# A change to a kernel

A Trainium2 kernel in raw Bass. Each change is traced through the code before it is run; then its result is given, and at the end why.

## The inputs

The reference program's inputs, by name, type and shape:

~~~text
L0_attn_x: float32 [16, 1024, 256]
L0_attn_q_w: float32 [256, 256]
L0_attn_q_b: float32 [256]
L0_attn_k_w: float32 [256, 256]
L0_attn_k_b: float32 [256]
L0_attn_v_w: float32 [256, 256]
L0_attn_v_b: float32 [256]
L0_attn_o_w: float32 [256, 256]
L0_attn_o_b: float32 [256]
L0_ffn_w_gate: float32 [704, 256]
L0_ffn_w_up: float32 [704, 256]
L0_ffn_w_down: float32 [256, 704]
L0_c: float32 [16, 256]
L0_wmod: float32 [256, 1536]
~~~

## The kernel

This version passes the check below. Parts that the changes do not touch are left out, as marked.

~~~python
import itertools
import math
from contextlib import ExitStack
import concourse.bass as bass
from concourse import mybir
ALU = mybir.AluOpType
ACT = mybir.ActivationFunctionType
AX = mybir.AxisListType
F32 = mybir.dt.float32
BF16 = mybir.dt.bfloat16
I32 = mybir.dt.int32
U32 = mybir.dt.uint32
P = 128
BANK = 512
B, S, D = 16, 1024, 256
H, HD = 16, 16
G = 4
NG = H // G
T = S // P
C = D // P
FF = 704
FH = FF // 2
GU = 2 * FF // P
FC = -(-FF // P)
BLOCK = 16
EPS = 1e-5
SPLIT = 6 * HD
KS = SPLIT + 6
KT = KS + 3
Q_PARTS = (0, 0, 0, 1, 1, 2)
K_PARTS = (0, 1, 2, 0, 1, 0)
VW = HD + 1
# ... lines 33 to 37 left out
PART_SLOT = (0, 1, 2, 0)
P_SLOTS = 3
NPAIR = T // 2
STEPS = [(kt, c) for c in range(2) for kt in range((c + 1) * T // 2)]
NS = len(STEPS)
# ... lines 43 to 63 left out
        self.bank, self.before, self.holder = {}, {}, {}
    def add(self, engine, event, cost, due, *after, lag=0.06, ring=None, takes=None, lock=None, banks=0, holder=None):
        self.jobs[engine, event] = (cost, due, [a for a in after if a], lag, ring, takes, lock, banks)
        if banks:
            self.holder[event] = holder or (self.RINGS[ring][1], event)
    def settle(self):
        jobs, done, free = self.jobs, {}, {e: 0.0 for e in self.order}
# ... lines 71 to 147 left out
        self.done = done
        self.rings = filled
        return self
def plan():
    p = Plan()
    L = 240.0
    def pe(event, cost, due, *after, ring, on, takes_cost, then=(), lock=None, banks=1):
# ... lines 155 to 169 stand in the diff
        last = None
        for u in range(4):
# ... lines 172 to 187 left out
    def maxima(b, at):
        n, last = 0, ("PE", ("S", b - 1, NG - 1, NT - 1))
        for g in range(NG):
            for j, (qt, _, heads) in enumerate(TILES):
# ... lines 192 to 198 stand in the diff
                n += heads * w
            old = ("MT", b, g - 1) if g else ("MT", b - 1, NG - 1)
# ... lines 201 to 226 left out
            normalise(b, g, due)
    def normalise(b, g, due):
# ... lines 229 to 247 stand in the diff
        for r in range(NPAIR):
            pe(("O", b, r), 1.75, at + 2.0 + r, ("POOL", ("MUL", b, 0)), ("POOL", ("MUL", b, 1)), ("POOL", ("WG", b)),
# ... lines 250 to 252 left out
        for r in range(NPAIR):
# ... lines 254 to 260 stand in the diff
            p.add("POOL", ("XQ", b, r), 2.6, due + 6, ("DVE", ("XQ", b, r)), takes="Q")
            pe(("XT", b, r), 0.55, due + 8, ("POOL", ("XQ", b, r)), ("PE", ("UP", *tile(2 * r - 3))),
               ring="A", on="ACT", takes_cost=0.59)
            for t in (2 * r, 2 * r + 1):
# ... lines 265 to 272 left out
                p.add("DVE", ("HR", b, t), 1.75, late + 4, ("DVE", ("UP", b, t)), ("DVE", ("HQ", *tile(t - 1))))
                p.add("DVE", ("HQ", b, t), 3.15, late + 6, ("DVE", ("HR", b, t)), ring="Q")
                p.add("POOL", ("HQ", b, t), 3.4, late + 8, ("DVE", ("HQ", b, t)), takes="Q")
                for k in range(2):
                    pe(("HT", b, t, k), 0.55 if k == 0 else 0.3, late + 12, ("POOL", ("HQ", b, t)),
                       ("PE", ("HT", b, t, 0)) if k else None, ("PE", ("DN", *tile(t - 2))), ring="A", on="ACT",
                       takes_cost=0.59 if k == 0 else 0.38)
                pe(("DN", b, t), 2.75, late + 14, ("ACT", ("HT", b, t, 1)), ("PE", ("DN", *tile(t - 1))), ring="D", on="DVE",
# ... lines 281 to 286 stand in the diff
        attention(b, b * L)
# ... lines 288 to 297 stand in the diff
    start_slope = 2.0 ** (-8.0 / H)
# ... lines 299 to 301 left out
    with ExitStack() as ctx:
        def sb(name, shape, dt=F32):
            return ctx.enter_context(nc.sbuf_tensor(name, shape, dt))
        def sem(name):
            return ctx.enter_context(nc.semaphore(name))
        banks = ctx.enter_context(nc.psum_tensor("banks", [P, Plan.BANKS * BANK], F32))
        qa = [sb(f"qa{g}", [P, G, S], BF16) for g in range(NG)]
        ka = [sb(f"ka{g}", [P, G, S], BF16) for g in range(NG)]
        arena = sb("arena", [P, P_SLOTS * G * BANK])
# ... lines 311 to 313 left out
        xa = sb("xa", [P, T, D])
# ... lines 315 to 317 left out
        featT = sb("featT", [P, C, S])
# ... lines 319 to 332 left out
        wqT, wkT, wvT, woT, wog = (sb(n, [P, C, D]) for n in ("wqT", "wkT", "wvT", "woT", "wog"))
        wguT = sb("wguT", [P, C, 2 * FF])
        wdT = sb("wdT", [P, FC, D])
        bqc, bkc = sb("bqc", [P, C]), sb("bkc", [P, C])
        bv_row, bo_row = sb("bv_row", [P, D]), sb("bo_row", [P, D])
        modc = sb("modc", [P, 2 * C, B])
        mask = sb("mask", [P, S], BF16)
        maskT = sb("maskT", [P, P], BF16)
        ident, identb = sb("ident", [P, P]), sb("identb", [P, P], BF16)
        stats = sb("stats", [P, T, 6])
        mv, rs = ([sb(f"{n}{k}", shape) for k in range(2)] for n, shape in (("mv", [P, T, 2]), ("rs", [P, T])))
# ... lines 344 to 347 left out
        topT = [sb(f"topT{n}", [3 * G * T, P], BF16) for n in range(2)]
# ... lines 349 to 356 stand in the diff
        csT = arena[:, D:D + C * B].rearrange("p (c n) -> p c n", c=C)
        mod = arena[0:B, 2 * D:8 * D].rearrange("p (a f) -> p a f", a=6)
        gate_abs = arena[0:B, 8 * D:9 * D]
        slope_row = xb[0][0:1, 0:8 * H].rearrange("p (a n) -> p a n", a=8)
# ... lines 361 to 368 stand in the diff
        o_free = sem("o_free")
        sums_in, rsums_ready, rsums_out, rsumT_in = sem("sums_in"), sem("rsums_ready"), sem("rsums_out"), sem("rsumT_in")
        outputs_in, normal = sem("outputs_in"), sem("normal")
        va_ready = sem("va_ready")
        x_in, ga_in, ffn_rows_in = sem("x_in"), sem("ga_in"), sem("ffn_rows_in")
        xr_in = [sem(f"xr_in{r}") for r in range(NPAIR)]
        stored = [sem(f"stored{r}") for r in range(NPAIR)]
        xn_ready = sem("xn_ready")
# ... lines 377 to 384 left out
        w_in = [sem(f"w_in{n}") for n in range(5)]
        pool_set, mask_set, ident_set, tiny_set, slope_in, cs_ready = (
# ... lines 387 to 393 stand in the diff
        def bank(event):
            first, number = PLAN.bank[event]
            return banks[:, first * BANK:(first + number) * BANK]
        in_a, in_d, in_q = NUMBER["A"], NUMBER["D"], NUMBER["Q"]
        block = ctx.enter_context(nc.Block())
        @block.sync
        def _(sp):
            sp.dma_start(c_sb[:, :], cond).then_inc(w_in[0], 16)
# ... lines 402 to 431 stand in the diff
                kind, b = e[0], e[1]
# ... lines 433 to 440 left out
                elif kind == "XIN":
                    r = e[2]
# ... lines 443 to 449 stand in the diff
                    sp.wait_ge(x2_done, b * T + 2 * r + 2)
# ... lines 451 to 454 left out
                elif kind == "MOVE":
# ... lines 456 to 463 left out
                    for r, part in enumerate(order):
                        sp.dma_start(dst[r * HD:(r + 1) * HD, :, :], src[half:half + 64, part, :]).then_inc(part_in[u, g], 16)
                elif kind == "TOP":
# ... lines 467 to 472 stand in the diff
                    sp.wait_ge(o_free, 2 * n + 2)
                    if kind == "DEN":
                        if n:
                            sp.wait_ge(rsums_ready, n)
                        sp.dma_start(sums[:, :], oT[HD:P:P // G, :]).then_inc(sums_in, 16)
# ... lines 478 to 483 stand in the diff
                                         oT[P // G * h:P // G * h + HD, :]).then_inc(outputs_in, 16)
# ... lines 485 to 504 left out
        def _(pe):
            def open_setup(e):
                if e in SETUP_A and SETUP_A.index(e) >= 2:
                    pe.wait_ge(a_free, SETUP_A.index(e) - 1)
                if e in SETUP_D and SETUP_D.index(e) >= 2:
                    pe.wait_ge(d_free, SETUP_D.index(e) - 1)
                return setup_bank(e)
            def open_banks(e, a=(), d=()):
                for sem, number, setup, read in ((a_free, in_a, SETUP_A, a), (d_free, in_d, SETUP_D, d)):
                    before = [number.get(o, 0) if o else len(setup) for o in PLAN.before[e]]
                    done = max(before + [number[r] for r in read])
                    if done:
                        pe.wait_ge(sem, done)
                copied = [(o[1] * NG + o[2]) * 2 + o[3] + 1 for o in PLAN.before[e] if o and o[0] == "CO"]
                if copied:
# ... lines 520 to 570 stand in the diff
                    if kind == "T":
# ... lines 572 to 604 left out
                    elif kind == "S":
# ... lines 606 to 608 left out
                        ps = open_banks(e)
# ... lines 610 to 615 stand in the diff
                                      start=True, stop=False, skip_group_check=True)
# ... lines 617 to 639 left out
                    elif kind == "U":
# ... lines 641 to 644 left out
                        for c in range(C):
# ... lines 646 to 653 stand in the diff
                                mm = pe.matmul(ps[:, t * D:(t + 1) * D], featT[:, c, (4 * half + t) * P:(4 * half + t + 1) * P],
# ... lines 655 to 668 left out
                    elif kind == "XT":
# ... lines 670 to 677 left out
                        mm.then_inc(a_full, 1)
                    elif kind in ("GA", "UP"):
# ... lines 680 to 686 stand in the diff
                            mm.then_inc(a_full, 1)
# ... lines 688 to 695 left out
                    elif kind == "HT":
# ... lines 697 to 699 left out
                        for j in range(4 if k == 0 else FC - 4):
                            mm = pe.transpose(ps[:, j * P:(j + 1) * P], hid[t % 2][:, (4 * k + j) * P:(4 * k + j + 1) * P],
                                              ident[:, :])
# ... lines 703 to 749 stand in the diff
                    if kind == "CO":
# ... lines 751 to 753 left out
                        if n:
                            act.wait_ge(outputs_in, 64 * n)
# ... lines 756 to 761 stand in the diff
                        _, _, g, s, j = e
                        _, w = span(s)
# ... lines 764 to 769 stand in the diff
                        nc.scalar.activation(probs[:, s % P_SLOTS, j * heads:(j + 1) * heads, 0:w],
                                             ps[:, 0:heads * w].rearrange("p (h q) -> p h q", h=heads), ACT.Exp).then_inc(a_free, 1)
# ... lines 772 to 776 left out
                    elif kind == "U":
# ... lines 778 to 781 left out
                        act.wait_ge(a_full, full)
# ... lines 783 to 788 stand in the diff
                    elif kind == "GA":
# ... lines 790 to 792 left out
                    elif kind == "HT":
                        _, _, t, k = e
                        nch = 4 if k == 0 else FC - 4
                        act.wait_ge(a_full, full)
                        nc.scalar.copy(hqT[t % 2][:, 4 * k:4 * k + nch, :],
# ... lines 798 to 806 stand in the diff
        def _(pool):
            nc.gpsimd.memset(ident[:, :], 0.0).then_inc(mask_set, 1)
# ... lines 809 to 812 left out
            for m in (ident, identb):
                nc.gpsimd.affine_select(out=m[:, :], in_=m[:, :], compare_op=ALU.not_equal, fill=1.0, base=0,
                                        pattern=[[-1, P]], channel_multiplier=1).then_inc(ident_set, 1)
            nc.gpsimd.affine_select(out=mask[:, S - P:S], in_=mask[:, S - P:S], compare_op=ALU.is_ge, fill=MASKED, base=0,
# ... lines 817 to 835 stand in the diff
                    for g in (0, 1):
# ... lines 837 to 850 left out
            def run():
                for e in PLAN.order["POOL"]:
# ... lines 853 to 855 left out
                    elif kind == "OB":
# ... lines 857 to 862 stand in the diff
                            pool.wait_ge(d_full, in_d["O", b - 1, NPAIR - 1])
# ... lines 864 to 895 left out
        def _(dve):
            steps = itertools.count(1)
            def step(ins):
                ins.then_inc(vector_step, 1)
                dve.wait_ge(vector_step, next(steps))
            def rsqrt(k):
                var, y = mv[k][:, :, 1], rs[k][:, :]
                v, a = ve[:, :], tn[:, :]
                step(nc.vector.tensor_scalar(v, var, EPS, None, ALU.add))
                step(nc.vector.tensor_scalar(y.bitcast(I32), v.bitcast(I32), -0.5, RSQRT_GUESS, ALU.mult, ALU.add))
                for _ in range(3):
                    step(nc.vector.tensor_tensor(a, y, y, ALU.mult))
                    step(nc.vector.scalar_tensor_tensor(out=a, in0=a, scalar=-0.5, in1=v, op0=ALU.mult, op1=ALU.mult))
                    step(nc.vector.scalar_tensor_tensor(out=y, in0=a, scalar=1.5, in1=y, op0=ALU.add, op1=ALU.mult))
            def moments(k, src, t0, n):
                for t in range(t0, t0 + n):
                    ins = nc.vector.bn_stats(stats[:, t, :], src[:, t, :])
                step(ins)
# ... lines 914 to 919 stand in the diff
                step(nc.vector.tensor_reduce(am, blocks(src), AX.X, ALU.max, apply_absolute_value=True))
# ... lines 921 to 929 left out
            def quantise(tile, n):
                nb = n // BLOCK
                m, am, sc, iv = tm[0][:, 0:n], amax["H"][:, 0:nb], scales["H"][0][:, 0:nb], inv["H"][:, 0:nb]
                block_scales(tile, am, sc, iv)
                step(round_to_grid(tile, iv, m))
                step(nc.vector.tensor_tensor(tile, tile, m, ALU.subtract))
                return nc.vector.tensor_tensor(blocks(tile), blocks(tile), spread(sc), ALU.mult)
            def run():
                for e in PLAN.order["DVE"]:
# ... lines 939 to 977 left out
                    elif kind == "N1":
                        dve.wait_ge(x_in, b * 16 + 16)
                        moments(0, xa, 4 * e[2], 4)
# ... lines 981 to 994 stand in the diff
                            ins = nc.vector.tensor_tensor(va[:, t + j, :, 0:HD], ps[:, j, :, :],
# ... lines 996 to 1063 left out
            nc.vector.memset(slope_row[:, 6, 0:6:2], 1.0)
            step(nc.vector.memset(slope_row[:, 7, 1:6:2], 1.0))
# ... lines 1066 to 1084 stand in the diff
                step(nc.vector.tensor_scalar(gate_abs, gate_abs, 0.25, None, ALU.max))
                step(nc.vector.tensor_scalar(mod[:, k, :], mod[:, k, :], 0.0, 2.0, ALU.is_ge, ALU.mult))
# ... lines 1087 to 1110 stand in the diff
    return float(np.float32(v))
def bf16(v):
# ... lines 1113 to 1143 left out
~~~

## The check

Each version is built for the chip and then run in the instruction-level simulator with its race detector on. The run must end, and the outputs must be finite and agree with the reference within bounds. A version can fail by a data race, a semaphore race, a deadlock, NaN or inf, wrong values, a read of memory that it has not written, or a refusal by the build. The simulator fills memory that was never written with NaN and refuses most reads of bytes that still belong to an earlier tile.

## Change 1, to the kernel above

~~~diff
--- before.py
+++ after.py
@@ -155,15 +155,14 @@
         p.add("PE", event, cost, due, *after, lag=0.22, ring=ring, lock=lock, banks=banks)
         p.add(on, event, takes_cost, due, ("PE", event), *then, takes=ring)
     def projections(b, at):
-        early = b == 0
         if b:
             p.add("SP", ("XA", b), 0.7, at, ("POOL", ("SPL", b - 1, 3)), lag=7.0)
-        for h in range(2):
-            p.add("DVE", ("N1", b, h), 2.4, at + 0.05 * L, ("SP", ("XA", b)) if b else None,
-                  ("DVE", ("N3", b - 1, 1)) if b else None, ("DVE", ("N1", b, 0)) if h else None)
-        p.add("DVE", ("N2", b), 2.2, at + 0.06 * L, ("DVE", ("N1", b, 1)))
-        for h in range(2):
-            p.add("DVE", ("N3", b, h), 1.75, at + 0.07 * L + h, ("DVE", ("N2", b)), ("DVE", ("N3", b, 0)) if h else None)
+            for h in range(2):
+                p.add("DVE", ("N1", b, h), 2.4, at + 0.05 * L, ("SP", ("XA", b)), ("DVE", ("N3", b - 1, 1)),
+                      ("DVE", ("N1", b, 0)) if h else None)
+            p.add("DVE", ("N2", b), 2.2, at + 0.06 * L, ("DVE", ("N1", b, 1)))
+            for h in range(2):
+                p.add("DVE", ("N3", b, h), 1.75, at + 0.07 * L + h, ("DVE", ("N2", b)), ("DVE", ("N3", b, 0)) if h else None)
         for c in range(C):
             for hf in range(2):
                 pe(("TR", b, c, hf), 0.5, at + 0.08 * L + c, ("DVE", ("N3", b, 1)), ("PE", ("V", b - 1, 1)), ring="A", on="ACT", takes_cost=0.8)
@@ -192,7 +191,8 @@
                 w = (qt + 1) * P
                 due = at + L * n / (NG * sum(h * (q + 1) * P for q, _, h in TILES)) - 30.0
                 pe(("S", b, g, j), 0.65 if qt == 0 else heads * (cols(w) + 0.11) if w <= BANK else cols(BANK) + cols(w - BANK), due, last,
-                   *((("SP", ("MOVE", b, u, g)) for u in (2 * (g // 2), 2 * (g // 2) + 1)) if j == 0 else ()),
+                   *([("SP", ("MOVE", b, u, g)) for u in (2 * (g // 2), 2 * (g // 2) + 1)]
+                     + [("DVE", ("QROW", b, g)), ("ACT", ("KROW", b, g))] if j == 0 else ()),
                    ring="D", on="DVE", takes_cost=(0.2 if w <= BANK else 0.33) + 1.042e-3 * w * heads, banks=-(-heads * tile_pitch(heads, w) // BANK),
                    then=(("DVE", ("SM", b, g - 1) if g else ("SM", b - 1, NG - 1)),) if j == 0 else ())
                 last = ("PE", ("S", b, g, j))
@@ -229,19 +229,32 @@
         old = (b, g - 1) if g else (b - 1, NG - 1)
         done = [("ACT", ("CO", b, g, c)) for c in range(2)]
         p.add("SP", ("DEN", b, g), 0.7, due, *done, ("DVE", ("RD", *old)), lag=4.0)
-        p.add("SP", ("NUM", b, g), 2.6, due + 1, *done, ("PE", ("O", b - 1, NPAIR - 1)), lag=7.0)
+        p.add("SP", ("NUM", b, g), 2.6, due + 1, *done, ("PE", ("O", b - 1, NPAIR - 1)), ("PE", ("WT", 0, GU // 2)), lag=7.0)
         p.add("DVE", ("RD", b, g), 0.4, due, ("SP", ("DEN", b, g)), ("SP", ("RDW", *old)))
         p.add("SP", ("RDW", b, g), 0.7, due, ("DVE", ("RD", b, g)), ("SP", ("RBC", *old)), lag=6.0)
         p.add("SP", ("RBC", b, g), 0.7, due, ("SP", ("RDW", b, g)), ("POOL", ("MUL", b, g // 2 - 1) if g >= 2 else ("MUL", b - 1, C - 1)), lag=7.0)
         if g % 2:
             p.add("POOL", ("MUL", b, g // 2), 2.4, due + 10.0, *((("SP", (k, b, n)) for n in (g - 1, g) for k in ("NUM", "RBC"))))
+    def weights():
+        for n in range(GU // 2 + 1):
+            p.add("DVE", ("WQ", 0, n), 5.1, 60.0 + 16.0 * n, ("DVE", ("WQ", 0, n - 1)), ring=None)
+            pe(("WT", 0, n), 1.1, 66.0 + 16.0 * n, ("DVE", ("WQ", 0, n)), ("PE", ("WT", 0, n - 1)), ring="A", on="ACT", takes_cost=0.6)
+        p.add("SP", ("DOWN", 0), 0.7, 120.0, ("PE", ("WT", 0, 3)), ("DVE", ("WQ", 0, GU // 2)), lag=5.0)
+        for m in range(C):
+            p.add("DVE", ("WQ", 0, GU // 2 + 1 + m), 6.3, 160.0 + 16.0 * m, ("SP", ("DOWN", 0)), ("DVE", ("WQ", 0, GU // 2 + m)))
+            for k in range(2):
+                pe(("WD", 0, m, k), 0.8, 166.0 + 16.0 * m, ("DVE", ("WQ", 0, GU // 2 + 1 + m)), ("PE", ("WD", 0, m, 0)) if k else ("PE", ("WD", 0, m - 1, 1)),
+                   ring="A", on="ACT", takes_cost=0.6)
+        for g in range(NG):
+            p.add("DVE", ("QROW", 0, g), 2.8, -30.0 + 20.0 * g, ("DVE", ("QROW", 0, g - 1)))
+            p.add("ACT", ("KROW", 0, g), 3.6, -30.0 + 20.0 * g, ("ACT", ("KROW", 0, g - 1)))
     def residual(b, at):
         p.add("SP", ("GROW", b), 0.7, at, ("POOL", ("WG", b - 1)), lag=3.0)
         p.add("POOL", ("OB", b), 0.75, at + 10.0, ("SP", ("GROW", b)), ("POOL", ("FOLD", b - 1, NPAIR - 1)))
         p.add("POOL", ("WG", b), 1.3, at + 12.0, ("POOL", ("OB", b)), ("PE", ("O", b - 1, NPAIR - 1)))
         p.add("SP", ("FROW", b), 0.7, at + L, ("POOL", ("RES", b - 1, T - 1)), lag=3.0)
         for r in range(NPAIR):
-            p.add("SP", ("XIN", b, r), 0.7, at + L * (r + 2) / NPAIR, ("SP", ("OUT", b - 1, r)), lag=3.0)
+            p.add("SP", ("XIN", b, r), 0.7, at + L * (r + 2) / NPAIR, ("SP", ("OUT", b - 1, r)) if b else ("PE", ("WD", 0, C - 1, 1)), lag=3.0)
             p.add("POOL", ("FOLD", b, r), 1.3, at + L * (r + 2) / NPAIR, ("SP", ("XIN", b, r)), ("POOL", ("OB", b)),
                   ("POOL", ("FOLD", b, r - 1)) if r else None)
     def feed_forward(b, at):
@@ -254,7 +267,7 @@
             due = first + r * every
             pair = lambda n: (b, r + n) if r + n >= 0 else (b - 1, r + n + NPAIR)
             tile = lambda t: (b, t) if t >= 0 else (b - 1, t + T)
-            p.add("DVE", ("LN", b, r), 2.6, due, ("DVE", ("LR", b)), ("SP", ("FROW", b)), ("PE", ("XT", *pair(-2))),
+            p.add("DVE", ("LN", b, r), 2.6, due, ("DVE", ("LR", b)), ("ACT", ("WT", 0, GU // 2)), ("ACT", ("WD", 0, C - 1, 1)), ("SP", ("FROW", b)), ("PE", ("XT", *pair(-2))),
                   ("DVE", ("HQ", *tile(2 * r - 3))))
             p.add("DVE", ("XR", b, r), 1.35, due + 2, ("DVE", ("LN", b, r)), ("DVE", ("XQ", *pair(-1))))
             p.add("DVE", ("XQ", b, r), 2.75, due + 4, ("DVE", ("XR", b, r)), ring="Q")
@@ -281,6 +294,7 @@
                    takes_cost=0.47, then=(("POOL", ("RES", *tile(t - 2))),))
                 p.add("POOL", ("RES", b, t), 0.8, late + 16, ("DVE", ("DN", b, t)), ("POOL", ("RES", *tile(t - 1))))
             p.add("SP", ("OUT", b, r), 0.7, due + every, ("POOL", ("RES", b, 2 * r + 1)), lag=3.5)
+    weights()
     for b in range(B):
         projections(b, (b - 1) * L)
         maxima(b, b * L - L / NG)
@@ -288,10 +302,8 @@
         residual(b, b * L)
         feed_forward(b, (b + 1) * L)
     return p.settle()
-SETUP = ([("CT",)] + [("MM", n) for n in range(3)] + [("MC",)]
-         + [("WT", n) for n in range(-(-GU // 2))] + [("WD", m, k) for m in range(C) for k in range(2)])
-SETUP_A = [e for e in SETUP if e[0] in ("CT", "MC", "WT", "WD")]
-SETUP_D = [e for e in SETUP if e[0] == "MM"]
+SETUP_A = [("CT",), ("MC",)]
+SETUP_D = [("MM", n) for n in range(3)]
 PLAN = plan()
 NUMBER = {r: {e: n for n, e in enumerate(setup + PLAN.rings[r], 1)} for r, setup in (("A", SETUP_A), ("D", SETUP_D), ("Q", []))}
 def adaln_block(nc, x, wq, bq, wk, bk, wv, bv, wo, bo, w_gu, w_down, cond, w_mod, out):
@@ -349,8 +361,8 @@
         amax, inv = ({k: sb(n + k, [P, w // BLOCK]) for k, w in (("X", 2 * D), ("H", FF))} for n in ("amax", "inv"))
         scales = {k: [sb(f"scale{k}{n}", [P, w // BLOCK]) for n in range(2)] for k, w in (("X", 2 * D), ("H", FF))}
         tiniest = sb("tiniest", [P, FF // BLOCK])
-        w_mod_sb = qa[0][:, 0:3, :].rearrange("p a n -> p (a n)").bitcast(F32)
-        w_mod_sb2 = qa[1][:, 0:3, :].rearrange("p a n -> p (a n)").bitcast(F32)
+        w_mod_sb = wguT[:, :, :].rearrange("p c n -> p (c n)")[:, 0:6 * D]
+        w_mod_sb2 = wdT[:, :, :].rearrange("p c n -> p (c n)")
         wraw = xr[:, :, :].rearrange("p t f -> p (t f)")
         wraw2 = onT[:, :, :].rearrange("p c q -> p (c q)")
         c_sb = arena[0:B, 0:D]
@@ -361,8 +373,8 @@
         slope_col = xb[1][:, 0:H]
         is_a, is_b = (xb[1][:, H + n:H + n + 1] for n in range(2))
         pos_a = oT[:, :]
-        pos_b = featT[:, 0, :]
-        ones = featT[:, 1, :]
+        pos_b = arena[:, 10 * D:14 * D]
+        ones = arena[:, 14 * D:18 * D]
         a_full, a_free = sem("a_full"), sem("a_free")
         d_full, d_free = sem("d_full"), sem("d_free")
         pv_done = sem("pv_done")
@@ -387,7 +399,7 @@
             sem(n) for n in ("pool_set", "mask_set", "ident_set", "tiny_set", "slope_in", "cs_ready"))
         banks_clear, pad_clear, rows_out = sem("banks_clear"), sem("pad_clear"), sem("rows_out")
         ones_set, pos_ready, key_rows = sem("ones_set"), sem("pos_ready"), sem("key_rows")
-        mod_ready, static_rows, wq_ready = (sem(n) for n in ("mod_ready", "static_rows", "wq_ready"))
+        norm_ready, mod_ready, static_rows, wq_ready = (sem(n) for n in ("norm_ready", "mod_ready", "static_rows", "wq_ready"))
         def setup_bank(event):
             n = SETUP_A.index(event) % 2 if event in SETUP_A else 2 + SETUP_D.index(event) % 2
             return banks[:, n * BANK:(n + 1) * BANK]
@@ -402,30 +414,26 @@
             sp.dma_start(w_mod_sb, w_mod[0:P, :]).then_inc(w_in[0], 16)
             sp.dma_start(w_mod_sb2, w_mod[P:2 * P, :]).then_inc(w_in[0], 16)
             sp.dma_start(xa[:, :, :], x[0].rearrange("(t p) f -> p t f", p=P)).then_inc(x_in, 16)
+            for dst, src in ((wqT, wq), (wkT, wk)):
+                sp.dma_start(dst[:, :, :], src.rearrange("(c p) n -> p c n", p=P)).then_inc(w_in[2], 16)
+            for dst, src in ((bqc, bq), (bkc, bk)):
+                sp.dma_start(dst[:, :], src).then_inc(w_in[2], 16)
+            sp.wait_ge(tiny_set, 1)
+            sp.dma_start(slope_col[SPLIT:KS, :], slope_row[0:1, 0:6, :]).then_inc(slope_in, 16)
+            sp.dma_start(is_a[SPLIT:KS, :], slope_row[0:1, 6, 0:6]).then_inc(slope_in, 16)
+            sp.dma_start(is_b[SPLIT:KS, :], slope_row[0:1, 7, 0:6]).then_inc(slope_in, 16)
+            for dst, src in ((wvT, wv), (woT, wo)):
+                sp.dma_start(dst[:, :, :], src.rearrange("(c p) n -> p c n", p=P)).then_inc(w_in[4], 16)
+            for dst, src in ((bv_row, bv), (bo_row, bo)):
+                sp.dma_start(dst[:, :], src.broadcast_to((P, D))).then_inc(w_in[4], 16)
             sp.dma_start(wraw[:, 0:8 * D].rearrange("p (n k) -> p n k", k=D),
                          w_gu[0:8 * P, :].rearrange("(n p) k -> p n k", p=P)).then_inc(w_in[1], 16)
             sp.dma_start(wraw2[:, 0:3 * D].rearrange("p (n k) -> p n k", k=D),
                          w_gu[8 * P:GU * P, :].rearrange("(n p) k -> p n k", p=P)).then_inc(w_in[1], 16)
-            for dst, src in ((wqT, wq), (wkT, wk), (wvT, wv), (woT, wo)):
-                sp.dma_start(dst[:, :, :], src.rearrange("(c p) n -> p c n", p=P)).then_inc(w_in[2], 16)
-            for dst, src in ((bqc, bq), (bkc, bk)):
-                sp.dma_start(dst[:, :], src).then_inc(w_in[2], 16)
-            for dst, src in ((bv_row, bv), (bo_row, bo)):
-                sp.dma_start(dst[:, :], src.broadcast_to((P, D))).then_inc(w_in[2], 16)
-            sp.wait_ge(tiny_set, 1)
-            sp.dma_start(slope_col[SPLIT:KS, :], slope_row[0:1, 0:6, :]).then_inc(slope_in, 16)
-            sp.dma_start(is_a[SPLIT:KS, :], slope_row[0:1, 6, 0:6]).then_inc(slope_in, 16)
-            sp.dma_start(is_b[SPLIT:KS, :], slope_row[0:1, 7, 0:6]).then_inc(slope_in, 16)
             sp.wait_ge(mod_ready, 1)
             for n, src in enumerate((2, 4, 3, 5)):
                 sp.dma_start(rows_dram[:, n * D:(n + 1) * D], mod[:, src, :]).then_inc(rows_out, 16)
-            sp.wait_ge(wq_ready, 6)
-            sp.wait_ge(a_full, in_a["WT", 3])
-            sp.dma_start(wraw[:, 0:2 * FF].rearrange("p (m k) -> p m k", m=C),
-                         w_down.rearrange("(m p) k -> p m k", p=P)).then_inc(w_in[3], 16)
             sp.wait_ge(rows_out, 64)
-            sp.wait_ge(static_rows, H)
-            sp.wait_ge(key_rows, NG)
             def batch_tiles(a, b, r):
                 return a[b].rearrange("(t p) f -> p t f", p=P)[:, 2 * r:2 * r + 2, :]
             for e in PLAN.order["SP"]:
@@ -443,7 +451,7 @@
                     if b:
                         sp.wait_ge(stored[r], b * 16)
                     else:
-                        sp.wait_ge(a_full, in_a["WD", C - 1, 1])
+                        sp.wait_ge(a_full, in_a["WD", 0, C - 1, 1])
                     sp.dma_start(xr[:, 2 * r:2 * r + 2, :], batch_tiles(x, b, r)).then_inc(xr_in[r], 16)
                 elif kind == "OUT":
                     r = e[2]
@@ -467,6 +475,11 @@
                     g = e[2]
                     sp.wait_ge(d_free, in_d["MT", b, g])
                     sp.dma_start(qa[g][KS:KT, :, :], topT[g % 2][:, :]).then_inc(top_in[g], 16)
+                elif kind == "DOWN":
+                    sp.wait_ge(wq_ready, GU // 2 + 1)
+                    sp.wait_ge(a_full, in_a["WT", 0, 3])
+                    sp.dma_start(wraw[:, 0:2 * FF].rearrange("p (m k) -> p m k", m=C),
+                                 w_down.rearrange("(m p) k -> p m k", p=P)).then_inc(w_in[3], 16)
                 elif kind in ("DEN", "NUM"):
                     g = e[2]
                     n = b * NG + g
@@ -478,6 +491,8 @@
                     else:
                         if b:
                             sp.wait_ge(d_full, in_d["O", b - 1, NPAIR - 1])
+                        else:
+                            sp.wait_ge(a_full, in_a["WT", 0, GU // 2])
                         half = 64 * (g % 2)
                         for h in range(G):
                             sp.dma_start(onT[half + HD * h:half + HD * (h + 1), g // 2, :],
@@ -520,51 +535,26 @@
                     pe.wait_ge(o_free, max(copied))
                 return bank(e)
             def setup():
-                for e in SETUP:
-                    kind = e[0]
-                    if kind == "CT":
-                        ps = open_setup(e)
-                        pe.wait_ge(banks_clear, 1)
-                        pe.wait_ge(ident_set, 4)
-                        pe.wait_ge(cs_ready, 1)
-                        for c in range(C):
-                            mm = pe.transpose(ps[:, c * B:(c + 1) * B], c_sb[:, c * P:(c + 1) * P], ident[0:B, 0:B])
-                        mm.then_inc(a_full, 1)
-                    elif kind == "MM":
-                        ps = open_setup(e)
-                        pe.wait_ge(w_in[0], 48)
-                        pe.wait_ge(a_free, in_a["CT",])
-                        for c, w in enumerate((w_mod_sb, w_mod_sb2)):
-                            mm = pe.matmul(ps[0:B, 0:BANK], csT[:, c, :], w[:, e[1] * BANK:(e[1] + 1) * BANK],
-                                           start=(c == 0), stop=(c == C - 1))
-                        mm.then_inc(d_full, 1)
-                    elif kind == "MC":
-                        ps = open_setup(e)
-                        pe.wait_ge(mod_ready, 1)
-                        for k in range(2 * C):
-                            src = mod[:, 1 - k // C, (k % C) * P:(k % C + 1) * P]
-                            mm = pe.transpose(ps[:, k * B:(k + 1) * B], src, ident[0:B, 0:B])
-                        mm.then_inc(a_full, 1)
-                    elif kind == "WT":
-                        ps = open_setup(e)
-                        pe.wait_ge(wq_ready, e[1] + 1)
-                        tiles = 2 if 2 * e[1] + 1 < GU else 1
-                        for c in range(C):
-                            for j in range(tiles):
-                                t = 2 * e[1] + j
-                                src = wraw[:, t * D:(t + 1) * D] if t < 8 else wraw2[:, (t - 8) * D:(t - 7) * D]
-                                mm = pe.transpose(ps[:, (c * tiles + j) * P:(c * tiles + j + 1) * P],
-                                                  src[:, c * P:(c + 1) * P], ident[:, :])
-                        mm.then_inc(a_full, 1)
-                    elif kind == "WD":
-                        _, m, k = e
-                        ps = open_setup(e)
-                        pe.wait_ge(wq_ready, 7 + m)
-                        for j in range(4 if k == 0 else FC - 4):
-                            a = m * FF + (4 * k + j) * P
-                            z = min(a + P, (m + 1) * FF)
-                            mm = pe.transpose(ps[0:z - a, j * P:(j + 1) * P], wraw[:, a:z], ident[:, :])
-                        mm.then_inc(a_full, 1)
+                ps = open_setup(("CT",))
+                pe.wait_ge(banks_clear, 1)
+                pe.wait_ge(ident_set, 4)
+                pe.wait_ge(cs_ready, 1)
+                for c in range(C):
+                    mm = pe.transpose(ps[:, c * B:(c + 1) * B], c_sb[:, c * P:(c + 1) * P], ident[0:B, 0:B])
+                mm.then_inc(a_full, 1)
+                pe.wait_ge(w_in[0], 48)
+                pe.wait_ge(a_free, in_a["CT",])
+                for n in range(3):
+                    ps = open_setup(("MM", n))
+                    for c, w in enumerate((w_mod_sb, w_mod_sb2)):
+                        mm = pe.matmul(ps[0:B, 0:BANK], csT[:, c, :], w[:, n * BANK:(n + 1) * BANK], start=(c == 0), stop=(c == C - 1))
+                    mm.then_inc(d_full, 1)
+                ps = open_setup(("MC",))
+                pe.wait_ge(norm_ready, 1)
+                for k in range(2 * C):
+                    src = mod[:, 1 - k // C, (k % C) * P:(k % C + 1) * P]
+                    mm = pe.transpose(ps[:, k * B:(k + 1) * B], src, ident[0:B, 0:B])
+                mm.then_inc(a_full, 1)
             def run():
                 for e in PLAN.order["PE"]:
                     kind, b = e[0], e[1]
@@ -610,6 +600,9 @@
                         if j == 0:
                             for u in (2 * (g // 2), 2 * (g // 2) + 1):
                                 pe.wait_ge(part_in[u, g], b * 96 + 96)
+                            if b == 0:
+                                pe.wait_ge(static_rows, G * g + G)
+                                pe.wait_ge(key_rows, g + 1)
                         triangle = mask[:, S - P:S]
                         if qt == 0:
                             pe.matmul(ps[:, :], identb[:, :], triangle.unsqueeze(1).broadcast_to((P, G, P)),
@@ -646,8 +639,31 @@
                             mm = pe.matmul(ps[:, :], w[:, c, m * P:(m + 1) * P], featT[:, c, hf * BANK:(hf + 1) * BANK],
                                            start=(c == 0), stop=(c == C - 1))
                         mm.then_inc(a_full, 1)
+                    elif kind == "WT":
+                        n = e[2]
+                        ps = open_banks(e)
+                        pe.wait_ge(wq_ready, n + 1)
+                        tiles = 2 if 2 * n + 1 < GU else 1
+                        for c in range(C):
+                            for j in range(tiles):
+                                a = 2 * n + j
+                                src = wraw[:, a * D:(a + 1) * D] if a < 8 else wraw2[:, (a - 8) * D:(a - 7) * D]
+                                mm = pe.transpose(ps[:, (c * tiles + j) * P:(c * tiles + j + 1) * P],
+                                                  src[:, c * P:(c + 1) * P], ident[:, :])
+                        mm.then_inc(a_full, 1)
+                    elif kind == "WD":
+                        _, _, m, k = e
+                        ps = open_banks(e)
+                        pe.wait_ge(wq_ready, GU // 2 + 2 + m)
+                        for j in range(4 if k == 0 else FC - 4):
+                            a = m * FF + (4 * k + j) * P
+                            z = min(a + P, (m + 1) * FF)
+                            mm = pe.transpose(ps[0:z - a, j * P:(j + 1) * P], wraw[:, a:z], ident[:, :])
+                        mm.then_inc(a_full, 1)
                     elif kind == "V":
                         half = e[2]
+                        if b == 0:
+                            pe.wait_ge(w_in[4], 16 * 4)
                         ps = open_banks(e, a=[("TR", b, c, half) for c in range(C)])
                         for t in range(4):
                             for c in range(C):
@@ -680,7 +696,7 @@
                         t = e[2]
                         src = xqT[(t // 2) % 2][:, :, (t % 2) * P:(t % 2 + 1) * P]
                         if kind == "GA":
-                            ps = open_banks(e, a=[("XT", b, t // 2)])
+                            ps = open_banks(e, a=[("XT", b, t // 2), ("WT", 0, GU // 2)])
                             for c in range(C):
                                 mm = pe.matmul(ps[:, 0:FH], src[:, c, :], wguT[:, c, e[3] * FH:(e[3] + 1) * FH],
                                                start=(c == 0), stop=(c == C - 1))
@@ -703,47 +719,24 @@
                         mm.then_inc(a_full, 1)
                     elif kind == "DN":
                         t = e[2]
-                        ps = open_banks(e, a=[("HT", b, t, 1)])
+                        ps = open_banks(e, a=[("HT", b, t, 1), ("WD", 0, C - 1, 1)])
                         for c in range(FC):
                             mm = pe.matmul(ps[:, 0:D], hqT[t % 2][:, c, :], wdT[:, c, :], start=(c == 0), stop=(c == FC - 1))
                         mm.then_inc(d_full, 1)
-            pe.wait_ge(w_in[2], 16 * 8)
             setup()
+            pe.wait_ge(w_in[2], 16 * 4)
             run()
         @block.scalar
         def _(act):
             def setup():
-                for e in SETUP_A:
-                    kind = e[0]
-                    ps = setup_bank(e)
-                    full = in_a[e]
-                    if kind == "CT":
-                        act.wait_ge(a_full, full)
-                        nc.scalar.copy(csT[:, :, :], ps[:, 0:C * B].rearrange("p (c n) -> p c n", c=C)).then_inc(a_free, 1)
-                    elif kind == "MC":
-                        for g in range(NG):
-                            act.wait_ge(pos_ready, 1)
-                            act.wait_ge(ones_set, g + 1)
-                            nc.scalar.copy(ka[g][SPLIT:KS, :, :],
-                                           pos_a[SPLIT:KS, :].unsqueeze(1).broadcast_to((6, G, S))).then_inc(key_rows, 1)
-                        act.wait_ge(a_full, full)
-                        nc.scalar.copy(modc[:, :, :], ps[:, 0:2 * C * B].rearrange("p (c n) -> p c n", n=B)).then_inc(a_free, 1)
-                        act.wait_ge(a_free, full)
-                    elif kind == "WT":
-                        tiles = 2 if 2 * e[1] + 1 < GU else 1
-                        act.wait_ge(a_full, full)
-                        nc.scalar.copy(wguT[:, :, 2 * e[1] * P:(2 * e[1] + tiles) * P],
-                                       ps[:, 0:C * tiles * P].rearrange("p (c n) -> p c n", c=C)).then_inc(a_free, 1)
-                    elif kind == "WD":
-                        _, m, k = e
-                        act.wait_ge(a_full, full)
-                        if k == 0:
-                            nc.scalar.copy(wdT[:, 0:4, m * P:(m + 1) * P],
-                                           ps[:, 0:4 * P].rearrange("p (c n) -> p c n", n=P)).then_inc(a_free, 1)
-                        else:
-                            act.wait_ge(pool_set, 1)
-                            nc.scalar.copy(wdT[:, 4, m * P:(m + 1) * P], ps[:, 0:P])
-                            nc.scalar.copy(wdT[0:FF % P, 5, m * P:(m + 1) * P], ps[0:FF % P, P:2 * P]).then_inc(a_free, 1)
+                act.wait_ge(a_full, in_a["CT",])
+                nc.scalar.copy(csT[:, :, :], setup_bank(("CT",))[:, 0:C * B].rearrange("p (c n) -> p c n", c=C)).then_inc(a_free, 1)
+                act.wait_ge(a_full, in_a["MC",])
+                nc.scalar.copy(modc[:, :, :], setup_bank(("MC",))[:, 0:2 * C * B].rearrange("p (c n) -> p c n", n=B)).then_inc(a_free, 1)
+                act.wait_ge(a_free, in_a["MC",])
+                act.wait_ge(w_in[2], 16 * 4)
+                nc.scalar.mul(bqc[:, :], bqc[:, :], 1.0 / math.sqrt(HD)).then_inc(cs_ready, 1)
+                act.wait_ge(cs_ready, 2)
             def run():
                 for e in PLAN.order["ACT"]:
                     kind, b = e[0], e[1]
@@ -756,6 +749,13 @@
                             act.wait_ge(sums_in, 16 * n)
                         nc.scalar.copy(oT[:, c * BANK:(c + 1) * BANK], bank(("PV", b, g, FIRST[c]))).then_inc(o_free, 1)
                         continue
+                    if kind == "KROW":
+                        g = e[2]
+                        act.wait_ge(pos_ready, 1)
+                        act.wait_ge(ones_set, g + 1)
+                        nc.scalar.copy(ka[g][SPLIT:KS, :, :],
+                                       pos_a[SPLIT:KS, :].unsqueeze(1).broadcast_to((6, G, S))).then_inc(key_rows, 1)
+                        continue
                     ps = bank(e)
                     full = in_a[e]
                     if kind == "T":
@@ -764,6 +764,7 @@
                         heads = together(s)
                         if (b, g, s, j) == (0, 0, 0, 0):
                             act.wait_ge(rows_out, 64)
+                            act.wait_ge(static_rows, H)
                         if j == 0 and (b * NG + g) * NS + s >= P_SLOTS:
                             act.wait_ge(pv_done, (b * NG + g) * NS + (s - P_SLOTS + 1))
                         act.wait_ge(a_full, full)
@@ -783,6 +784,22 @@
                         bias, factor = (bqc, 1.0 / math.sqrt(HD)) if name == "q" else (bkc, 1.0)
                         nc.scalar.activation(qk[u % 2][:, hf * BANK:(hf + 1) * BANK], ps[:, :], ACT.Identity,
                                              bias=bias[:, m:m + 1], scale=factor).then_inc(a_free, 1)
+                    elif kind == "WT":
+                        n = e[2]
+                        tiles = 2 if 2 * n + 1 < GU else 1
+                        act.wait_ge(a_full, full)
+                        nc.scalar.copy(wguT[:, :, 2 * n * P:(2 * n + tiles) * P],
+                                       ps[:, 0:C * tiles * P].rearrange("p (c n) -> p c n", c=C)).then_inc(a_free, 1)
+                    elif kind == "WD":
+                        _, _, m, k = e
+                        act.wait_ge(a_full, full)
+                        if k == 0:
+                            nc.scalar.copy(wdT[:, 0:4, m * P:(m + 1) * P],
+                                           ps[:, 0:4 * P].rearrange("p (c n) -> p c n", n=P)).then_inc(a_free, 1)
+                        else:
+                            act.wait_ge(pad_clear, 3)
+                            nc.scalar.copy(wdT[:, 4, m * P:(m + 1) * P], ps[:, 0:P])
+                            nc.scalar.copy(wdT[0:FF % P, 5, m * P:(m + 1) * P], ps[0:FF % P, P:2 * P]).then_inc(a_free, 1)
                     elif kind == "XT":
                         act.wait_ge(a_full, full)
                         nc.scalar.copy(xqT[e[2] % 2][:, :, :], ps[:, :].rearrange("p (c n) -> p c n", c=C)).then_inc(a_free, 1)
@@ -798,9 +815,6 @@
                                        ps[:, 0:nch * P].rearrange("p (c n) -> p c n", n=P)).then_inc(a_free, 1)
             act.wait_ge(w_in[0], 48)
             nc.scalar.activation(c_sb[:, :], c_sb[:, :], ACT.Silu).then_inc(cs_ready, 1)
-            act.wait_ge(w_in[2], 16 * 8)
-            nc.scalar.mul(bqc[:, :], bqc[:, :], 1.0 / math.sqrt(HD)).then_inc(cs_ready, 1)
-            act.wait_ge(cs_ready, 2)
             setup()
             run()
         @block.gpsimd
@@ -817,19 +831,21 @@
                                     pattern=[[-1, P]], channel_multiplier=1).then_inc(ident_set, 1)
             nc.gpsimd.affine_select(out=maskT[:, :], in_=maskT[:, :], compare_op=ALU.is_ge, fill=MASKED, base=0,
                                     pattern=[[1, P]], channel_multiplier=-1).then_inc(ident_set, 1)
-            nc.gpsimd.memset(wdT[:, FC - 1, :], 0.0).then_inc(pool_set, 1)
             for n, (dst, base, pattern) in enumerate(((pos_a, -S // 2, [[P, T], [0, P]]), (pos_b, 0, [[0, T], [1, P]]))):
-                pool.wait_ge(pool_set, n + 1)
+                if n:
+                    pool.wait_ge(pool_set, n)
                 nc.gpsimd.iota(dst[SPLIT:KS, :].rearrange("p (t n) -> p t n", t=T), pattern=pattern, base=base,
                                channel_multiplier=0, allow_small_or_imprecise_dtypes=True).then_inc(pool_set, 1)
+            pool.wait_ge(pool_set, 2)
+            nc.gpsimd.memset(ones[SPLIT:KS, :], 1.0).then_inc(pool_set, 1)
             pool.wait_ge(pool_set, 3)
-            nc.gpsimd.memset(ones[SPLIT:KS, :], 1.0).then_inc(pool_set, 1)
-            pool.wait_ge(pool_set, 4)
             for g in range(NG):
                 nc.gpsimd.memset(ka[g][SPLIT:KT, :, :], 1.0).then_inc(ones_set, 1)
                 pool.wait_ge(ones_set, g + 1)
             for m in range(2):
                 nc.gpsimd.memset(hid[m][:, FF:FC * P], 0.0).then_inc(pad_clear, 1)
+            pool.wait_ge(d_full, in_d["MM", 2])
+            nc.gpsimd.memset(wdT[:, FC - 1, :], 0.0).then_inc(pad_clear, 1)
             def split(b, u):
                 dst = parts[PART_SLOT[u]]
                 if u == 3:
@@ -857,6 +873,8 @@
                         pool.wait_ge(ga_in, b * 16 + 16)
                         if b:
                             pool.wait_ge(folded, b * NPAIR)
+                        else:
+                            pool.wait_ge(w_in[4], 16 * 4)
                         nc.gpsimd.tensor_tensor(obg[:, :], bo_row[:, :], ga_row[:, :], ALU.mult).then_inc(obg_ready, 1)
                     elif kind == "WG":
                         if b:
@@ -914,6 +932,11 @@
                 for t in range(t0, t0 + n):
                     ins = nc.vector.bn_aggr(mv[k][:, t, :], stats[:, t, :])
                 step(ins)
+            def normal_rows(tiles):
+                for t in tiles:
+                    ins = nc.vector.tensor_scalar(xa[:, t, :], xa[:, t, :], mv[0][:, t, 0:1], rs[0][:, t:t + 1],
+                                                  ALU.subtract, ALU.mult)
+                ins.then_inc(xn_ready, 1)
             blocks = lambda ap: ap.rearrange("p (n k) -> p n k", k=BLOCK)
             spread = lambda ap: ap.unsqueeze(2).broadcast_to((P, ap.shape[-1], BLOCK))
             def block_scales(src, am, sc, iv):
@@ -981,14 +1004,30 @@
                     elif kind == "N2":
                         rsqrt(0)
                     elif kind == "N3":
-                        for t in range(4 * e[2], 4 * e[2] + 4):
-                            ins = nc.vector.tensor_scalar(xa[:, t, :], xa[:, t, :], mv[0][:, t, 0:1], rs[0][:, t:t + 1],
-                                                          ALU.subtract, ALU.mult)
-                        ins.then_inc(xn_ready, 1)
+                        normal_rows(range(4 * e[2], 4 * e[2] + 4))
+                    elif kind == "QROW":
+                        g = e[2]
+                        for i in range(G):
+                            nc.vector.tensor_scalar(qa[g][SPLIT:KS, i, :], ones[SPLIT:KS, :],
+                                                    slope_col[SPLIT:KS, g * G + i:g * G + i + 1], None, ALU.mult).then_inc(static_rows, 1)
+                    elif kind == "WQ":
+                        n = e[2]
+                        if n <= GU // 2:
+                            dve.wait_ge(w_in[1], 32)
+                            w = 2 * D if 2 * n + 1 < GU else D
+                            tile = wraw[:, 2 * n * D:2 * n * D + w] if n < 4 else wraw2[:, (2 * n - 8) * D:(2 * n - 8) * D + w]
+                        else:
+                            dve.wait_ge(w_in[3], 16)
+                            m, w = n - GU // 2 - 1, FF
+                            tile = wraw[:, m * FF:(m + 1) * FF]
+                        quantise(tile, w).then_inc(wq_ready, 1)
+                        dve.wait_ge(wq_ready, n + 1)
                     elif kind == "V":
                         t = 4 * e[2]
                         if b:
                             dve.wait_ge(pv_done, b * NG * NS)
+                        else:
+                            dve.wait_ge(w_in[4], 16 * 4)
                         dve.wait_ge(d_full, in_d[e])
                         ps = bank(e).rearrange("p (t h w) -> p t h w", t=4, h=H)
                         for j in range(4):
@@ -1066,19 +1105,28 @@
             dve.sem_inc(tiny_set, 1)
             nc.vector.memset(va[:, :, :, HD:VW], 1.0)
             nc.vector.memset(tiniest[:, :], 1e-12)
-            dve.wait_ge(pool_set, 4)
+            def mod_copy(n):
+                e = ("MM", n)
+                dve.wait_ge(d_full, in_d[e])
+                nc.vector.tensor_copy(mod[:, 2 * n:2 * n + 2, :],
+                                      setup_bank(e)[0:B, :].rearrange("p (a f) -> p a f", a=2)).then_inc(d_free, 1)
+            dve.wait_ge(x_in, 16)
+            moments(0, xa, 0, T)
+            rsqrt(0)
+            mod_copy(0)
+            dve.wait_ge(d_free, in_d["MM", 0])
+            nc.vector.tensor_scalar(mod[:, 1, :], mod[:, 1, :], 1.0, None, ALU.add).then_inc(norm_ready, 1)
+            for half in range(2):
+                normal_rows(range(4 * half, 4 * half + 4))
+            dve.wait_ge(pool_set, 3)
             dve.wait_ge(slope_in, 48)
             step(nc.vector.tensor_scalar(pos_b[SPLIT:KS, :], pos_b[SPLIT:KS, :], is_b[SPLIT:KS, :], None, ALU.mult))
             nc.vector.scalar_tensor_tensor(out=pos_a[SPLIT:KS, :], in0=pos_a[SPLIT:KS, :], scalar=is_a[SPLIT:KS, :],
                                            in1=pos_b[SPLIT:KS, :], op0=ALU.mult, op1=ALU.add).then_inc(pos_ready, 1)
-            for n in range(3):
-                e = ("MM", n)
-                dve.wait_ge(d_full, in_d[e])
-                nc.vector.tensor_copy(mod[:, 2 * n:2 * n + 2, :],
-                                      setup_bank(e)[0:B, :].rearrange("p (a f) -> p a f", a=2)).then_inc(d_free, 1)
+            for n in (1, 2):
+                mod_copy(n)
             dve.wait_ge(d_free, in_d["MM", 2])
-            for k in (1, 4):
-                step(nc.vector.tensor_scalar(mod[:, k, :], mod[:, k, :], 1.0, None, ALU.add))
+            step(nc.vector.tensor_scalar(mod[:, 4, :], mod[:, 4, :], 1.0, None, ALU.add))
             for k in (2, 5):
                 step(nc.vector.scalar_tensor_tensor(out=gate_abs, in0=mod[:, k, :], scalar=-1.0, in1=mod[:, k, :],
                                                     op0=ALU.mult, op1=ALU.max))
@@ -1087,24 +1135,7 @@
                 step(nc.vector.scalar_tensor_tensor(out=mod[:, k, :], in0=mod[:, k, :], scalar=-1.0, in1=gate_abs,
                                                     op0=ALU.add, op1=ALU.mult))
             dve.sem_inc(mod_ready, 1)
-            for g in range(NG):
-                for i in range(G):
-                    nc.vector.tensor_scalar(qa[g][SPLIT:KS, i, :], ones[SPLIT:KS, :],
-                                            slope_col[SPLIT:KS, g * G + i:g * G + i + 1], None, ALU.mult).then_inc(static_rows, 1)
-            dve.wait_ge(static_rows, H)
-            dve.wait_ge(key_rows, NG)
-            dve.wait_ge(w_in[1], 32)
-            for n in range(-(-GU // 2)):
-                w = 2 * D if 2 * n + 1 < GU else D
-                tile = wraw[:, 2 * n * D:2 * n * D + w] if n < 4 else wraw2[:, (2 * n - 8) * D:(2 * n - 8) * D + w]
-                quantise(tile, w).then_inc(wq_ready, 1)
-                dve.wait_ge(wq_ready, n + 1)
-            dve.wait_ge(w_in[3], 16)
-            for m in range(C):
-                tile = wraw[:, m * FF:(m + 1) * FF]
-                quantise(tile, FF).then_inc(wq_ready, 1)
-                dve.wait_ge(wq_ready, 7 + m)
-            dve.wait_ge(w_in[2], 16 * 8)
+            dve.wait_ge(pos_ready, 1)
             run()
 def f32(v):
     import numpy as np
~~~

### Trace

1. Hunks in order.
- `projections`: N1/N2/N3 are planned only for b>0.
- `maxima`: S with j==0 depends on QROW and KROW in the plan.
- `normalise`/`weights`: new events WQ, WT, DOWN, WD, QROW, KROW; NUM follows WT 5.
- XIN, LN and `weights()`: plan edges only.
- SETUP_A is CT, MC; SETUP_D is MM 0..2.
- `w_mod_sb` moves onto wguT, `w_mod_sb2` onto wdT.
- `pos_b` and `ones` move from featT to arena.
- New semaphore `norm_ready`.
- SP: loads split into w_in[2] (4 DMAs) and w_in[4] (4 DMAs); waits on static_rows and key_rows dropped; DOWN event; NUM b==0 waits WT.
- PE: setup shortened; S waits static_rows and key_rows; WT and WD in run; V waits w_in[4]; GA and DN read lists grow.
- ACT: bqc scaling after MC; KROW, WT, WD in run; first T waits static_rows.
- POOL: wdT pad memset moved to the end on pad_clear; pool_set counts drop by one; OB waits w_in[4].
- DVE: batch-0 norm in setup, `mod_copy`, QROW and WQ in run, V waits w_in[4], final wait pos_ready.

2. Constants: GU = 11, GU//2 = 5, FC = 6, so WT is n = 0..5. WQ n = 0..5 raises wq_ready to 1..6 and WQ 6, 7 to 7, 8. WT waits n+1, DOWN waits 6, WD waits 7+m; these match the old `7 + m`. WQ 4 takes wraw2[0:512] and WQ 5 takes wraw2[512:768], inside the 3·D = 768 loaded. The counts w_in[2] = 64, w_in[4] = 64 and w_in[1] = 32 agree with their waits.

3. Shapes of the aliases. wguT flat is 2·1408 = 2816 ≥ 1536. wdT flat is 6·256 = 1536, equal to w_mod's 6·D. The arena holds 3·4·512 = 6144 columns; pos_b is 2560:3584 and ones is 3584:4608, both 1024 wide and clear of c_sb, csT, mod and gate_abs (below 2304). Both stay fp32 in SBUF, legal for iota and memset on GpSimd.

4. Do writes to wguT/wdT race the MM reads? ACT's WT and WD copies follow `act.wait_ge(a_full, in_a["MC",])`, which PE raises after MM 0..2, and matmuls complete in order. POOL's pad memset of wdT waits `d_full >= in_d["MM", 2]` = 3, raised on the last MM. It also follows the w_mod DMA through PE's `w_in[0]` 48. pad_clear counts 2 hid memsets plus this one, so ACT's wait of 3 needs all three. Closed.

5. pool_set: iota pos_a gives 1, wait 1, iota pos_b gives 2, wait 2, memset ones gives 3, wait 3. DVE waits 3. The counts are consistent.

6. Setup deadlock? DVE `mod_copy(0)` waits d_full 1 and gives d_free 1, then norm_ready. PE MM 2 waits `d_free >= 1` and MC waits norm_ready. MC transposes only `mod[:, 1]` and `mod[:, 0]`, both from mod_copy(0); later DVE writes touch rows 2..5. No cycle arises. cs_ready: PE waits 1, and the second increment comes after ACT sees MC, which lies after that wait, so only the Silu can meet it.

7. Batch-0 norm. `moments` and `rsqrt` end in `step`, so `normal_rows` reads settled mv and rs. xn_ready gets 2 increments, as the two N3 events gave. featT no longer holds pos_b or ones, so early TR copies into it are free of that alias.

8. Does probs overwrite `ones` or `pos_b` too early? If probs lies in arena (its line is left out), the first T has `rows_out` 64 and `static_rows` H; QROW ran after DVE's `wait_ge(pos_ready, 1)`. That covers both. QROW g precedes S(0,g) in the plan, and `maxima` chains S(0,3) without needing T. Whether PE places every S(0,·) so that no cycle with the first T forms depends on `settle`, which is left out. QROW 3 is due at 30 and needs only QROW 2.

9. The dropped SP waits `static_rows` H and `key_rows` NG. `pos_a = oT[:, :]`, and KROW reads `pos_a[96:102]` on ACT. CO writes `oT[:, c*BANK:(c+1)*BANK]` on ACT. CO(0,0) follows S(0,0), which waits key_rows ≥ 1 only. Is KROW 3's read ordered before CO(0,0)'s write? KROW 3 is due at 30; S(0,3) is due near −60+180−30 = 90 and waits key_rows 4. CO(0,0) waits on PV of group 0, whose place against S(0,3) is set by the left-out plan. KROW 3 is very likely earlier in ACT's FIFO, and this is write after read on one engine. The Trainium skill ("PSUM — Partial Sum Buffer") says the ScalarE queue is strict FIFO, which gives issue order. A semaphore chain exists through ACT's later a_free increments that PE waits on, so this is possible but unlikely.

10. MOVE writes rows 0..95 of qa and ka, while QROW and KROW write 96..101, so they are disjoint. POOL's memset of `ka[g][96:105]` precedes KROW through ones_set. TOP writes `qa[g][102:105]` after MT, which follows S. qa no longer holds w_mod. These close.

11. slope_row and slope_col live in xb[0] and xb[1]. QROW now reads `slope_col` (xb[1][96:102, 0:16]) during run, until due time 30. The writers of xb are left out. If they are DVE feed-forward steps of batch 0, they come after LR and long after static_rows is waited on by PE and ACT. If xb serves the split of q/k, nothing printed orders it against QROW. The deciding lines are not printed.

12. wraw2 = onT. NUM b==0 waits `a_full >= in_a["WT", 0, 5]`, which follows wq_ready 6. POOL MUL follows NUM. wraw = xr: DOWN waits wq_ready 6 and WT 3, the last reader of wraw; XIN waits WD 1,1. FOLD follows XIN. Closed.

13. Shared quantise scratch: `amax["H"]`, `scales["H"][0]`, `inv["H"]`, `tm[0]`. WQ now runs during batch-0 attention. The plan puts LN(b,r) after ACT WD 1,1, so HQ and XQ follow on DVE, and each WQ ends with `dve.wait_ge(wq_ready, n + 1)`. Whether `tm` aliases parts or arena is in the left-out lines 315–332.

14. Bank reuse after setup. `open_banks` waits len(setup) on both a_free (2) and d_free (3) for a bank with no earlier holder, so a TR cannot take bank 2 while mod_copy(2) reads it. GA and DN wait a_free of WT 5 and WD 1,1. In WD k=1 the first copy has no increment, as before, and the second carries it.

15. w_in[4] readers: PE V, DVE V and POOL OB wait 64. WG reads woT after OB on POOL, so the wait precedes it. bkc is covered by ACT's w_in[2] wait. KROW leaves before `bank(e)` and QROW does not call it; the `kind` preamble of the DVE loop is left out. Plan edges to DVE N3 of batch 0 now name a missing job; V of b−1 = −1 is missing too, and the handling in `settle` is left out.

16. No printed line forces a fault. The open risks are the oT reuse in step 9 and the unprinted aliases in steps 11 and 13, all races if real. The riskiest new access is probs overwriting `ones` in arena, closed by `act.wait_ge(static_rows, H)`. The forecast is a pass, with a data race as the next most likely result.

Verdict before the run: it passes the check (chance of passing: 62 in 100).

### Result

The version failed with a data race.

~~~text
RaceCondition: Serialization hazard (Pool instruction with Q7 core 6 writing SBUF partitions 96-111 then Pool instruction with Q7 core 0 writing SBUF partitions 96-111): the earlier instruction is Pool instruction #13 and engine Pool is only synchronized with Pool instructions through #8 when the current instruction issues; two Q7 cores both reading, or both writing, the same 16 SBUF partitions at the same time can corrupt data and hang the Pool engine (seen on trn2 hardware). Make the Pool engine wait for the earlier instruction's completion before it issues the current one.
Earlier instruction:
I-32984 :  PL TensorScalarAffineSelect out=[dt.bfloat16@maskT_set:[[128, 128], [1, 128]]] in=[R[Pool_val_-10374682_32985], dt.bfloat16@maskT_set:[[128, 128], [1, 128]]] base=0 pattern=[[1, 128]] channel_multiplier=-1 compare_op=AluOpType.is_ge fill_value=nan  update:S[ident_set]++1
Current instruction:
I-32987 :  PL Iota out=[dt.float32@oT_set+98304:[[1024, 6], [1, 1024]]] pattern=[[128, 8], [0, 128]] base=-512 channel_multiplier=0  update:S[pool_set]++1
~~~

## Trying a fix

The message pairs Pool instruction #13, the `affine_select` on `maskT`, with the first `iota`, into `oT`. The first starts at partition 0, so Q7 core 6 writes partitions 96-111; `pos_a[SPLIT:KS, :]` starts at SPLIT = 96, so core 0 writes that range. Pool is synchronised only through #8. Before the change, the `wdT` memset stood between them and `pool.wait_ge(pool_set, 1)` waited for it, which also covered the earlier Pool work. The change moved that memset and put the first wait under `if n:`, so n = 0 waits for nothing. The repair has to wait for `maskT`, the last `ident_set` increment. PE's `wait_ge(ident_set, 4)` gives the total: ident, identb, mask, maskT. That needs no new count. The later Pool setup crossings already wait: the `ka` memsets on `ones_set`, while the `hid` and moved `wdT` memsets all start at 0.

~~~diff
--- before.py
+++ after.py
@@ -835,4 +835,6 @@
                 if n:
                     pool.wait_ge(pool_set, n)
+                else:
+                    pool.wait_ge(ident_set, 4)
                 nc.gpsimd.iota(dst[SPLIT:KS, :].rearrange("p (t n) -> p t n", t=T), pattern=pattern, base=base,
                                channel_multiplier=0, allow_small_or_imprecise_dtypes=True).then_inc(pool_set, 1)
~~~

The first `iota` now issues only after all four masks are complete, and the other start-96 writes follow through `pool_set` and `ones_set`. The wait depends only on earlier Pool work, so it forms no cycle. The run stopped early in setup, so later faults may be hidden: left-out aliases of `xb`, `arena` or `tm`, a left-out wait on `pad_clear` that meets its third increment, and the planned order of KROW against CO. These leave a moderate risk. Chance of passing: 73 in 100.

The patched version passed the check.

The run confirms that waiting for the four selects that raise `ident_set` (two fill identities, two fill masks) removes the reported hazard and that no further fault shows in the simulator; the patched version was not run on a chip. The patch cures the fault with real order: the iota issues only once the `maskT` select is complete. It gives up only the overlap of that iota with those selects and puts one wait in place of the one that was dropped. The rest of the change stands, and the printed Pool setup lines show no other place to mend. The forecast's left-out aliases and waits were guesses, marked as possible.

## Why change 1 failed

The rule that decides the case is that two Q7 cores must not both write, or both read, the same 16 partitions at once, even in different tensors. It comes from the message, and the Trainium skill ("GPSIMD Engine Reference") agrees that consecutive Pool instructions are no barrier between cores. The passing kernel was protected by the wait of 1 on the full-width `wdT` memset, which each core reached only after its share of the select. The message reports corruption and hangs on trn2.

The trace in hindsight. Step 5 went wrong: "iota pos_a gives 1, wait 1, iota pos_b gives 2, wait 2 … The counts are consistent." The counts are right, but the step begins at the iota and never looks at the instruction before it. Step 1 had recorded the dropped n = 0 wait only as "pool_set counts drop by one", so the trace in effect treated it as numbering. Step 4 checked the moved memset at its new place only.

The diff prints the evidence: the `maskT` select as context, the removed memset, and the wait turned into `if n:`. Every other printed Pool setup instruction that starts at partition 96 (the second iota and the memsets of `ones` and `ka[g]`) has directly in front of it a wait on a semaphore that the Pool instruction before it raises; the first iota alone lost its wait.

Step 16's "No printed line forces a fault" is false. The risks of steps 9, 11 and 13 stand unchanged in the patched version and were not reported there, which settles nothing about the chip.

To carry over. When a Pool instruction and the wait on its semaphore are moved or removed, check which earlier Pool instructions that wait also covered. Look for an instruction whose operand starts at another partition than that of an earlier Pool instruction not yet waited for, so that two different cores reach the same 16 partitions, even on different tensors.
